# A change to a kernel

A Trainium2 kernel in raw Bass. Each change is traced through the code before it is run; then its result is given, and at the end why.

## The inputs

From the reference program:

~~~python
kernel_name = 'mk_decoder_preln_d1_seqx_r8_2d7449'
~~~

The reference program's inputs, by name, type and shape:

~~~text
x: float32 [2, 256, 512]
ctx_4096: float32 [2, 512, 512]
L0_attn_norm_w: float32 [512]
L0_attn_in_proj_w: float32 [18560, 512]
L0_attn_conv_w: float32 [10240, 4]
L0_attn_conv_b: float32 [10240]
L0_attn_dt_bias: float32 [128]
L0_attn_A_log: float32 [128]
L0_attn_Dp: float32 [128]
L0_attn_gnorm_w: float32 [8192]
L0_attn_out_proj_w: float32 [512, 8192]
L0_xattn_x1_scale: float32 [1]
L0_xattn_x1_zp: float32 [1]
L0_xattn_x2_scale: float32 [1]
L0_xattn_x2_zp: float32 [1]
L0_ffn_W_up: float32 [512, 512]
L0_ffn_gate_w: float32 [4, 512]
L0_ffn_expert_bias: float32 [4]
L0_ffn_lora_A: float32 [4, 8, 512]
L0_ffn_lora_B: float32 [4, 512, 8]
~~~

## The kernel

This version passes the check below. Parts that the changes do not touch are left out, as marked.

~~~python
from contextlib import ExitStack
import numpy as np
import concourse.bass as bass
from concourse import mybir
P = 128
D_MODEL = 512
KT = D_MODEL // P
TOK = 512
BLK = TOK // P
SEQS, SEQ = 2, 256
GROUPS = 8
PAIRS = 8
HEADS = 16
HD = 64
TILES = 2 * PAIRS + 2
CONVS = PAIRS + 2
WRING = 3
LEAD = 2
RING = 4
HALF = PAIRS // 2
TAPS = 4
PAD_TILES = 4
ROW = 32
EPS = 1e-5
MASKED = -1e30
EXPERTS, RANK = 4, 8
LORA = EXPERTS * RANK
ROUND = float(2 ** 23)
MID = 128.0
# ... lines 30 to 32 left out
ACT = mybir.ActivationFunctionType
ALU = mybir.AluOpType
AX_X = mybir.AxisListType.X
CREDIT = 2
O_CREDIT = 2 * BLK
A_CREDIT = BLK
def decoder_program(nc, x, w_in, conv_tab, d_tab, gn_tab, nw_tab, dtb_tab, alog_tab, w_out, ctx_in,
# ... lines 40 to 43 left out
    with ExitStack() as stack:
        def sem(name):
            return stack.enter_context(nc.semaphore(name))
        base = (nc.sbuf_base + 63) // 64 * 64
        top = [base]
        place = {}
        def put(name, shape, dt, at=None):
            size = int(np.prod(shape[1:])) * (2 if dt == BF16 else 4)
            where = top[0] if at is None else at[0]
            t = nc.alloc_sbuf_tensor_at(name, shape, dt, offset=where)
            place[name] = where
            if at is None:
                top[0] = where + (size + 31) // 32 * 32
            else:
                at[0] = where + (size + 31) // 32 * 32
            return t
# ... lines 60 to 65 left out
        ones_r = put("ones_r", [ROW + 2, P], F32R)
        conv_all = put("conv_all", [P, GROUPS, CONVS, TAPS + 1], F32)
        d_all = put("d_all", [P, GROUPS, PAIRS], F32)
        gn_all = put("gn_all", [P, GROUPS, PAIRS], F32)
# ... lines 70 to 72 left out
        dtd_all = put("dtd_all", [P, SEQS, P], F32)
        conv_g = put("conv_g", [P, CONVS, TAPS + 1], F32)
        d_g = put("d_g", [P, PAIRS], F32)
        gn_g = put("gn_g", [P, PAIRS], F32)
# ... lines 77 to 170 left out
        ps_p = [stack.enter_context(nc.psum_tensor(f"ps_p{i}", [P, TOK], F32)) for i in range(2)]
        ps_a = stack.enter_context(nc.psum_tensor("ps_a", [P, 2, TOK], F32))
        ps_t = stack.enter_context(nc.psum_tensor("ps_t", [P, TOK], F32))
        ps_y = stack.enter_context(nc.psum_tensor("ps_y", [P, TOK], F32))
        ps_o = stack.enter_context(nc.psum_tensor("ps_o", [P, TOK], F32))
        ps_x = stack.enter_context(nc.psum_tensor("ps_x", [P, TOK], F32))
# ... lines 177 to 193 left out
        tapped = sem("tapped")
        conved = sem("conved")
        conv_tanh = sem("conv_tanh")
        silu_made = sem("silu_made")
        gate_tanh = sem("gate_tanh")
        gate_made = sem("gate_made")
        conv_tab_set = sem("conv_tab_set")
# ... lines 201 to 212 left out
        state_made = sem("state_made")
        prev_made = sem("prev_made")
        y_made = sem("y_made")
        y1_made = sem("y1_made")
# ... lines 217 to 254 left out
        out_made = sem("out_made")
        def past(eng, s, count):
            if isinstance(count, int) and count < 1:
                return
            eng.wait_ge(s, count)
        def following(g, u, by):
            return (g + (u + by) // PAIRS, (u + by) % PAIRS)
        def exists(last, u, by):
            return not last or u + by < PAIRS
        def run_steps(eng, step):
            for u in range(HALF):
                step(0, u, False, u)
            with eng.Fori(0, GROUPS - 1) as g:
                for u in range(HALF, PAIRS):
                    step(g, u, False, None)
                for u in range(HALF):
                    step(g + 1, u, False, None)
            for u in range(HALF, PAIRS):
                step(GROUPS - 1, u, True, None)
        def projects(u, last, first):
            return exists(last, u, LEAD) and (first is None or u + LEAD >= RING)
        def finishes(u, last, first):
            return exists(last, u, LEAD - 1) and (first is None or u - 1 + LEAD >= RING)
        def hid_tile(u):
            return 2 + 2 * u
        def gate_tile(u):
            return 3 + 2 * u
        def conv_of(t):
            return t if t < 2 else 1 + t // 2
        def free_slot(g, u):
            return O_CREDIT + 2 * BLK * g - (BLK if u < HALF else 0)
        def turn_bank(k):
            return ps_t if k % 2 == 0 else ps_y
        def turn_bank_bf(k):
            return turn_bank(k)[:, 0:TOK // 2].bitcast(BF16)
# ... lines 290 to 292 left out
        def _(sp):
            def load_w(p, t):
                past(sp, w_lo_made, TILES * p + t - WRING + 1)
                sp.dma_start(w_raw[:, t % WRING, :],
                             w_in[bass.ds(TILES * p + t, 1)].rearrange("o p d -> p (o d)")
                             ).then_inc(w_in_s[t % WRING], 16)
            def load_wo(g, u):
                past(sp, wo_lo_made, CREDIT + PAIRS * g + u - 1)
                sp.dma_start(wo_raw[:, u % 2, :],
                             w_out[bass.ds(PAIRS * g + u, 1)].rearrange("o p d -> p (o d)")
                             ).then_inc(wo_in_s[u % 2], 16)
            def load_rows(g, u):
                past(sp, acs_spread, PAIRS * g + u - 1)
                for h in range(2):
                    sp.dma_start(rows[ROW * h:ROW * h + 2, u % 2, :].bitcast(F32),
                                 acs_rows[:, bass.ds(PAIRS * g + u, 1), h].rearrange("s o t -> s (o t)")
                                 ).then_inc(rows_in[u % 2], 16)
# ... lines 310 to 333 left out
            load_wo(0, 1)
            def step(g, u, last, first):
                if exists(last, u, 2):
                    load_rows(*following(g, u, 2))
                if projects(u, last, first):
                    load_w(*weights_ahead(g, u, 0))
                if exists(last, u, 2):
                    load_wo(*following(g, u, 2))
                if projects(u, last, first):
                    load_w(*weights_ahead(g, u, 1))
                    if u == 5 and not last or u == 6:
                        load_w(*weights_ahead(g, u, 2))
            def weights_ahead(g, u, i):
                p, v = following(g, u, LEAD)
                t = hid_tile(v) + i - (1 if u == 6 else 0)
                return p, t + 5
            run_steps(sp, step)
# ... lines 351 to 365 left out
        def _(pool):
# ... lines 367 to 384 left out
            def c_decayed(g, u):
                if u == 0:
                    pool.wait_ge(c_copied, g + 1)
                pool.wait_ge(e_made, PAIRS * g + u + 1)
                pool.wait_ge(y_made, CREDIT + PAIRS * g + u - 1)
                for h in range(2):
                    ins = nc.gpsimd.tensor_tensor(c_dec[:, u % 2, h], eacs[:, u % 2, h], c_cur[:], ALU.mult)
                ins.then_inc(cdec_made, 1)
            def low_part(g, u):
                pool.wait_ge(y_hi_made, PAIRS * g + u + 1)
                pool.wait_ge(o_made, free_slot(g, u))
                nc.gpsimd.tensor_tensor(y_lo[:, u, :], yg[:, u % 2, :], y_hi[:, u, :].bitcast(F32),
                                        ALU.subtract).then_inc(y_lo_made, 1)
            def norm(g):
                pool.wait_ge(ss_kept, g + 1)
                pool.wait_ge(o_added, A_CREDIT + 2 * BLK * g)
                nc.gpsimd.tensor_tensor(rstd_g[:], ss_g[:], half_f[:], ALU.pow).then_inc(rstd_made, 1)
            c_decayed(0, 0)
            def step(g, u, last, first):
                if exists(last, u, 1):
                    c_decayed(*following(g, u, 1))
                low_part(g, u)
                if u == 0 and first is None:
                    norm(g - 1)
            run_steps(pool, step)
# ... lines 410 to 416 left out
        def _(act):
            act.sem_inc(ysq_made, CREDIT)
            act.sem_inc(prev_made, CREDIT)
            act.wait_ge(tabs_in, 16 * 7)
            nc.scalar.activation(neg_a[:], alog[:], ACT.Exp).then_inc(act_pre, 1)
            act.wait_ge(wdt_in, 16)
            nc.scalar.activation(wdt_hi[:], wdt_raw[:], ACT.Copy).then_inc(act_pre, 1)
            def hi_part(p, t):
                act.wait_ge(w_in_s[t % WRING], 96 * p + 16 * (t // WRING + 1))
                past(act, proj_made, TILES * p + t - WRING + 1)
                nc.scalar.activation(w_hi[:, t % WRING, :], w_raw[:, t % WRING, :],
                                     ACT.Copy).then_inc(w_hi_made, 1)
            hi_part(0, 0)
            hi_part(0, 1)
            for k in range(KT):
                act.wait_ge(pe_pre, k + 1)
# ... lines 433 to 438 left out
            def tap(p, t):
                i = conv_of(t)
                act.wait_ge(proj_made, TILES * p + t + 1)
                past(act, silu_made, CONVS * p + i - 1)
                nc.scalar.activation(cacc[:, i % 2].rearrange("c b t -> c (b t)"), ps_p[t % 2][:],
                                     ACT.Identity, bias=conv_g[:, i, TAPS:TAPS + 1],
                                     scale=conv_g[:, i, TAPS - 1:TAPS]).then_inc(tapped, 1)
            def tanh_conv(p, t):
                i = conv_of(t)
                act.wait_ge(conved, 3 * (CONVS * p + i) + 3)
                nc.scalar.activation(th[:, i % 2, :], cacc[:, i % 2].rearrange("c b t -> c (b t)"),
                                     ACT.Tanh).then_inc(conv_tanh, 1)
            def tanh_gate(p, u):
                act.wait_ge(proj_made, TILES * p + gate_tile(u) + 1)
                past(act, gate_made, PAIRS * p + u)
                nc.scalar.activation(thg[:], ps_p[1][:], ACT.Tanh, scale=0.5).then_inc(gate_tanh, 1)
            def exp_rows(g, u):
                act.wait_ge(acs_spread, PAIRS * g + u + 1)
                act.wait_ge(cdec_made, CREDIT + PAIRS * g + u - 1)
                nc.scalar.activation(
                    eacs[:, u % 2], ps_a[:].rearrange("n h (b c i) -> n h b c i", b=SEQS, c=2)[:, :, :, 1, :],
                    ACT.Exp).then_inc(e_made, 1)
            def exp_decay(g, u):
                if u == 0:
                    act.wait_ge(head_tabs, g + 1)
                act.wait_ge(acs_masked, PAIRS * g + u + 1)
                act.wait_ge(y_made, CREDIT + PAIRS * g + u - 1)
                for h in range(2):
                    for b in range(BLK):
                        ins = nc.scalar.activation(
                            decay[:, u % 2, h, b * P:(b + 1) * P], ps_a[:, h, b * P:(b + 1) * P], ACT.Exp,
                            bias=nacs_g[:, b, 2 * u + h:2 * u + h + 1])
                ins.then_inc(l_made, 1)
            def keep_state(g, u):
                act.wait_ge(state_made, CREDIT + PAIRS * g + u + 1)
                act.wait_ge(y_made, CREDIT + PAIRS * g + u - 1)
                nc.scalar.copy(prev[:, u % 2], ps_x[:, 0:2 * P].rearrange("n (b c) -> n b c", b=SEQS)
                               ).then_inc(prev_made, 1)
            def high_and_square(g, u):
                act.wait_ge(yg_made, PAIRS * g + u + 1)
                act.wait_ge(o_made, free_slot(g, u))
                nc.scalar.activation(y_hi[:, u, :], yg[:, u % 2, :], ACT.Copy).then_inc(y_hi_made, 1)
                act.wait_ge(ysum_made, CREDIT + PAIRS * g + u - 1)
                nc.scalar.activation(ysq[:, u % 2, :], yg[:, u % 2, :], ACT.Square).then_inc(ysq_made, 1)
            def hi_part_out(g, u):
                if u == 0:
                    act.wait_ge(out_tab_set, g + 1)
                act.wait_ge(wo_in_s[u % 2], 64 * g + 16 * (u // 2 + 1))
                act.wait_ge(o_made, free_slot(g, u))
                nc.scalar.activation(wo_hi[:, u, :], wo_raw[:, u % 2, :], ACT.Copy,
                                     scale=gn_g[:, u:u + 1]).then_inc(wo_hi_made, 1)
            def keep_bc(g):
                act.wait_ge(b_turned, g + 1)
                past(act, state_made, CREDIT + PAIRS * g)
                nc.scalar.copy(b_tok[:], ps_t[:, 0:2 * P].rearrange("n (b c) -> n b c", b=SEQS)
                               ).then_inc(btok_made, 1)
                act.wait_ge(silu_made, CONVS * g + 2)
                act.wait_ge(cdec_made, CREDIT + PAIRS * g)
                nc.scalar.copy(c_cur[:], c_t[:].rearrange("n (b c i) -> n b c i", b=SEQS, c=2)[:, :, 1, :]
                               ).then_inc(c_copied, 1)
            def keep_half(g, b):
                act.wait_ge(o_made, O_CREDIT + 2 * BLK * g + b + 1)
                nc.scalar.copy(o_part[:, b, :], ps_o[:]).then_inc(o_kept, 1)
            for t in (0, 1):
                act.wait_ge(conv_tab_set, 1)
                hi_part(0, t + 2)
                tap(0, t)
                tanh_conv(0, t)
            act.wait_ge(vec_pre, V_ACS)
            for b in range(SEQS):
                nc.scalar.activation(dtd_h[:, b, :], acs_h[:, 2 * b * P:(2 * b + 1) * P], ACT.Exp,
                                     scale=-1.0, bias=acs_h[:, (2 * b + 1) * P - 1:(2 * b + 1) * P]
                                     ).then_inc(act_pre, 1)
            hi_part(0, 4)
            tap(0, 2)
            hi_part(0, 5)
            tanh_conv(0, 2)
            tanh_gate(0, 0)
            act.wait_ge(pe_pre, PE_ACS_T)
            nc.scalar.activation(nacs_all[:].rearrange("t b h -> t (b h)"), ps_y[:], ACT.Copy,
                                 scale=-1.0).then_inc(act_pre, 1)
            keep_bc(0)
            exp_rows(0, 0)
            exp_decay(0, 0)
            for u in range(1, RING):
                hi_part(0, hid_tile(u) + 2)
                tap(0, hid_tile(u))
                hi_part(0, hid_tile(u) + 3)
                if u == 1:
                    keep_state(0, 0)
                tanh_conv(0, hid_tile(u))
                tanh_gate(0, u)
            def step(g, u, last, first):
                near = exists(last, u, 1)
                ahead = projects(u, last, first)
                p, v = following(g, u, LEAD)
                nxt = following(g, u, 1)
                if near:
                    exp_rows(*nxt)
                hi_part_out(g, u)
                if u == 6 and ahead:
                    hi_part(p, 3)
                if ahead:
                    hi_part(p, hid_tile(v) + 2)
                if near:
                    exp_decay(*nxt)
                high_and_square(g, u)
                if u == 7 and near:
                    keep_bc(nxt[0])
                if u == 6 and ahead:
                    tap(p, 1)
                    tanh_conv(p, 1)
                if ahead:
                    tap(p, hid_tile(v))
                if near:
                    keep_state(*nxt)
                if ahead:
                    hi_part(p, hid_tile(v) + 3)
                    tanh_conv(p, hid_tile(v))
                if u >= HALF:
                    keep_half(g, u - HALF)
                if ahead:
                    tanh_gate(p, v)
                if u == 5 and not last:
                    hi_part(g + 1, 2)
                    act.wait_ge(conv_tab_set, g + 2)
                    tap(g + 1, 0)
                    tanh_conv(g + 1, 0)
            run_steps(act, step)
            for s in range(SEQS):
                for k in range(KT):
                    act.wait_ge(lvl1_turned, KT * s + k + 1)
                    nc.scalar.copy(lvl1_t[:, k, 2 * s * P:2 * (s + 1) * P],
                                   turn_bank_bf(k)[:, 0:2 * P]).then_inc(lvl1_kept, 1)
            for s in range(SEQS):
                for k in range(KT):
                    act.wait_ge(n_turned, KT * s + k + 1)
                    nc.scalar.copy(n_tt[:, k, 2 * s * P:2 * (s + 1) * P],
                                   turn_bank(k)[:, 0:2 * P]).then_inc(n_kept, 1)
        @block.tensor
        def _(pe):
            pe.sem_inc(y_made, CREDIT)
            pe.sem_inc(state_made, CREDIT)
            pe.sem_inc(o_made, O_CREDIT)
            pe.sem_inc(ss_summed, 1)
            def three(bank, stat_hi, stat_lo, mov_hi, mov_lo, first, last):
                nc.tensor.matmul(bank, stat_hi, mov_hi, start=first, stop=False)
                nc.tensor.matmul(bank, stat_lo, mov_hi, start=False, stop=False)
                return nc.tensor.matmul(bank, stat_hi, mov_lo, start=False, stop=last)
            pe.wait_ge(pool_pre, G_CONST)
            for k in range(KT):
                if k >= 2:
                    pe.wait_ge(vec_pre, V_HLO + k - 2)
                for b in range(BLK):
                    if k == 0:
                        pe.wait_ge(vec_pre, V_HS + b)
                    ins = nc.tensor.transpose(turn_bank(k)[:, b * P:(b + 1) * P],
# ... lines 596 to 603 left out
            def project(p, t):
                pe.wait_ge(w_lo_made, TILES * p + t + 1)
                if t == 0:
                    past(pe, conved, 3 * CONVS * p)
                elif t == 1:
                    past(pe, gate_made, PAIRS * p)
                elif t == 2:
                    past(pe, conved, 3 * (CONVS * p + 1))
                elif t == 3:
                    past(pe, conved, 3 * (CONVS * p + 2))
                elif t % 2 == 0:
                    pe.wait_ge(conved, 3 * (CONVS * p + conv_of(t)))
                else:
                    pe.wait_ge(gate_made, PAIRS * p + t // 2 - 1)
                s = t % WRING
# ... lines 619 to 623 left out
            def turn_hid(g, u):
                past(pe, hcd_made, PAIRS * g + u)
                if u == 0:
                    pe.wait_ge(btok_made, g + 1)
                pe.wait_ge(silu_made, CONVS * g + 2 + u + 1)
                for b in range(BLK):
                    ins = nc.tensor.transpose(ps_t[:, b * P:(b + 1) * P],
                                              hid[:, u % RING, b * P:(b + 1) * P], ident[:])
                ins.then_inc(hid_turned, 1)
            def spread(g, u):
                pe.wait_ge(rows_in[u % 2], 32 * HALF * g + 32 * (u // 2 + 1))
                past(pe, l_made, PAIRS * g + u)
                for h in range(2):
                    r = slice(ROW * h, ROW * h + 2)
                    ins = nc.tensor.matmul(ps_a[:, h, :], ones_r[r, :], rows[r, u % 2, :], start=True, stop=True)
                ins.then_inc(acs_spread, 1)
            def add_mask(g, u):
                pe.wait_ge(e_made, PAIRS * g + u + 1)
                for h in range(2):
                    ins = nc.tensor.matmul(ps_a[:, h, :], ident_bf[:],
                                           mask_bf[:].rearrange("j b i -> j (b i)"),
                                           start=False, stop=True, skip_group_check=True)
                ins.then_inc(acs_masked, 1)
            def states(g, u):
                pe.wait_ge(hcd_made, PAIRS * g + u + 1)
                if u == 0:
                    pe.wait_ge(cb_kept, g + 1)
                    pe.wait_ge(btok_made, g + 1)
                else:
                    pe.wait_ge(prev_made, CREDIT + PAIRS * g + u)
                if u == 2:
                    past(pe, ss_kept, g)
                for b in range(SEQS):
                    ins = nc.tensor.matmul(ps_x[:, b * P:(b + 1) * P], b_tok[:, b, :],
                                           hcd[:, u % 2, b, :], start=True, stop=True)
                ins.then_inc(state_made, 1)
            def scan(g, u):
                pe.wait_ge(m_made, PAIRS * g + u + 1)
                pe.wait_ge(hc_made, PAIRS * g + u + 1)
                pe.wait_ge(prev_made, CREDIT + PAIRS * g + u + 1)
                pe.wait_ge(cdec_made, CREDIT + PAIRS * g + u + 1)
                past(pe, y1_made, PAIRS * g + u)
                r = u % 2
                for b in range(BLK):
                    for h in range(2):
                        ch = slice(h * HD, (h + 1) * HD)
                        dst = ps_y[ch, b * P:(b + 1) * P]
                        ins = nc.tensor.matmul(dst, hc[:, r, b, ch], decay[:, r, h, b * P:(b + 1) * P],
                                               start=True, stop=(b % 2 == 0))
                    if b % 2 == 1:
                        for h in range(2):
                            ch = slice(h * HD, (h + 1) * HD)
                            dst = ps_y[ch, b * P:(b + 1) * P]
                            ins = nc.tensor.matmul(dst, prev[:, r, b // 2, ch], c_dec[:, r, h, b // 2, :],
                                                   start=False, stop=True)
                ins.then_inc(y_made, 1)
            def group_products(g):
                pe.wait_ge(silu_made, CONVS * g + 2)
                past(pe, hcd_made, PAIRS * g)
                for b in range(SEQS):
                    ins = nc.tensor.transpose(ps_t[:, b * P:(b + 1) * P],
                                              b_t[:, 2 * b * P:(2 * b + 1) * P], ident[:])
                ins.then_inc(b_turned, 1)
                past(pe, prev_made, CREDIT + PAIRS * g)
                for b in range(BLK):
                    ins = nc.tensor.matmul(ps_x[:, b * P:(b + 1) * P], b_t[:, b * P:(b + 1) * P],
                                           c_t[:, b * P:(b + 1) * P], start=True, stop=True)
                ins.then_inc(cb_made, 1)
            def sum_squares(g):
                pe.wait_ge(ysum_made, CREDIT + PAIRS * g + PAIRS)
                if not (isinstance(g, int) and g == last_group):
                    pe.wait_ge(prev_made, CREDIT + PAIRS * g + PAIRS + 2)
                for b in range(BLK):
                    ins = nc.tensor.matmul(ps_x[:, b:b + 1], ysum[:, b * P:(b + 1) * P], ones_f[:, 0:1],
                                           start=True, stop=True)
                ins.then_inc(ss_summed, 1)
            def out_half(g, half, b):
                if b == 0:
                    pe.wait_ge(y_lo_made, CREDIT + PAIRS * g + HALF * (half + 1))
                    pe.wait_ge(wo_lo_made, CREDIT + PAIRS * g + HALF * (half + 1))
                if half == 0 and b == 0:
                    pe.wait_ge(o_added, A_CREDIT + 2 * BLK * g)
                elif half == 0 or b == 0:
                    pe.wait_ge(o_kept, BLK * g + (b if half == 0 else BLK))
                else:
                    pe.wait_ge(o_added, A_CREDIT + 2 * BLK * g + 2 * b - 1)
                t = slice(b * P, (b + 1) * P)
                for u in range(HALF * half, HALF * (half + 1)):
                    ins = three(ps_o[:], y_hi[:, u, t], y_lo[:, u, t], wo_hi[:, u, :], wo_lo[:, u, :],
                                u % HALF == 0, u % HALF == HALF - 1)
                ins.then_inc(o_made, 1)
            for t in range(4):
                project(0, t)
            pe.wait_ge(vec_pre, V_ACS)
            for b in range(BLK):
                ins = nc.tensor.transpose(ps_y[:, b * P:(b + 1) * P], acs_h[:, b * P:(b + 1) * P], ident[:])
            ins.then_inc(pe_pre, 1)
            for b in range(BLK):
                ins = nc.tensor.transpose(ps_t[:, b * P:(b + 1) * P], dt_h[:, b * P:(b + 1) * P], ident[:])
            ins.then_inc(pe_pre, 1)
            pe.wait_ge(vec_pre, V_DTD)
            for b in range(SEQS):
                ins = nc.tensor.transpose(ps_x[:, b * P:(b + 1) * P], dtd_h[:, b, :], ident[:])
            ins.then_inc(pe_pre, 1)
            pe.wait_ge(vec_pre, V_TOK)
            group_products(0)
            turn_hid(0, 0)
            spread(0, 0)
            project(0, 4)
            add_mask(0, 0)
            states(0, 0)
            for t in range(5, 2 + 2 * RING):
                project(0, t)
            def step(g, u, last, first):
                near = exists(last, u, 1)
                ahead = projects(u, last, first)
                p, v = following(g, u, LEAD)
                nxt = following(g, u, 1)
                if near:
                    spread(*nxt)
                scan(g, u)
                if near:
                    add_mask(*nxt)
                if u == 7 and near:
                    group_products(nxt[0])
                elif near:
                    turn_hid(*nxt)
                if u == 6 and ahead:
                    project(p, 1)
                if ahead:
                    project(p, hid_tile(v))
                if u == 7 and near:
                    turn_hid(*nxt)
                elif near:
                    states(*nxt)
                if u == 0 and first is None:
                    sum_squares(g - 1)
                if u >= HALF:
                    out_half(g, 0, u - HALF)
                elif first is None:
                    out_half(g - 1, 1, u)
                if u == 7 and near:
                    states(*nxt)
                if ahead:
                    project(p, gate_tile(v))
                if u == 5 and not last:
                    project(g + 1, 0)
            run_steps(pe, step)
            for s in range(SEQS):
                pe.wait_ge(lvl2_made, s + 1)
                for k in range(KT):
                    ins = nc.tensor.matmul(ps_p[s][:], ones_bf[:], lvl2[:, s, k, :], start=(k == 0),
                                           stop=(k == KT - 1))
                ins.then_inc(col_summed, 1)
            sum_squares(last_group)
            for b in range(BLK):
                out_half(last_group, 1, b)
            for s in range(SEQS):
                for k in range(KT):
                    past(pe, lvl1_kept, KT * s + k - 1)
                    for b in (2 * s, 2 * s + 1):
                        if k == 0:
                            pe.wait_ge(lvl1_made, b + 1)
                        ins = nc.tensor.transpose(turn_bank_bf(k)[:, b % 2 * P:(b % 2 + 1) * P],
                                                  lvl1[:, b, k * P:(k + 1) * P], ident_bf[:])
                    ins.then_inc(lvl1_turned, 1)
# ... lines 790 to 810 left out
            for s in range(SEQS):
                blocks = (2 * s, 2 * s + 1)
                for k in range(KT):
                    past(pe, n_kept, KT * s + k - 1)
                    for b in blocks:
                        if k == 0:
# ... lines 817 to 820 left out
                if s == 0:
                    pe.wait_ge(ffn_in, 48)
                    pe.wait_ge(rows_kept, 2)
                else:
                    pe.wait_ge(z_kept, 1)
                pe.wait_ge(n_kept, KT * (s + 1))
# ... lines 827 to 846 left out
        def _(dve):
            pre = [0]
            def mark(ins):
                ins.then_inc(vec_pre, 1)
                pre[0] += 1
                return pre[0]
# ... lines 853 to 859 left out
                dve.wait_ge(vec_pre, b + 1)
                mark(nc.vector.bn_aggr(mv[:, b, :], stats[:, b, :]))
            dve.wait_ge(vec_pre, pre[0])
            n = mark(nc.vector.tensor_scalar_add(var_e[:], mv[:, :, 1], EPS))
            assert n == V_VAR
            dve.wait_ge(act_pre, 2)
            n = mark(nc.vector.tensor_tensor(wdt_lo[:], wdt_raw[:], wdt_hi[:].bitcast(F32), ALU.subtract))
            assert n == V_WDT
            mark(nc.vector.tensor_scalar_mul(neg_a[:], neg_a[:], -1.0))
            dve.wait_ge(pool_pre, G_CONST + 1)
            mark(nc.vector.tensor_tensor(both[:], rstd_t[:], rstd_t[:], ALU.mult))
            dve.wait_ge(vec_pre, pre[0])
            mark(nc.vector.tensor_tensor(both[:], both[:], mv[:, :, 1], ALU.mult))
            dve.wait_ge(vec_pre, pre[0])
            n = mark(nc.vector.tensor_scalar_add(ms_e[:], both[:], EPS))
            assert n == V_MS
            for b in range(BLK):
                mark(nc.vector.tensor_scalar(acc[:, b, :], xt[:, b, :], mv[:, b, 0:1], rstd_t[:, b:b + 1],
                                             ALU.subtract, ALU.mult))
            dve.wait_ge(pool_pre, G_CONST + 2)
            for b in range(BLK):
                dve.wait_ge(vec_pre, V_MS + 1 + b)
                n = mark(nc.vector.tensor_scalar(hs[:, b, :], acc[:, b, :], rms[:, b:b + 1], None, ALU.mult))
                assert n == V_HS + b
            n = mark(nc.vector.tensor_copy(ones_r[:], one_row[0:ROW + 2, :]))
            dve.wait_ge(tabs_in, 16 * 7)
            mark(nc.vector.tensor_scalar_mul(conv_all[:], conv_all[:], 0.5))
            dve.wait_ge(vec_pre, pre[0])
            def conv_table(p):
                nc.vector.tensor_copy(conv_g[:], conv_all[:, bass.ds(p, 1)].rearrange(
                    "c o u k -> c (o u) k")).then_inc(conv_tab_set, 1)
                dve.wait_ge(conv_tab_set, p + 1)
            conv_table(0)
            def lo_part(p, t):
                dve.wait_ge(w_hi_made, TILES * p + t + 1)
                s = t % WRING
                nc.vector.tensor_tensor(w_lo[:, s, :], w_raw[:, s, :], w_hi[:, s, :].bitcast(F32),
                                        ALU.subtract).then_inc(w_lo_made, 1)
            lo_part(0, 0)
            lo_part(0, 1)
            for k in range(KT):
                dve.wait_ge(act_pre, 3 + k)
                n = mark(nc.vector.scalar_tensor_tensor(
                    out=h_lo[:, k, :], in0=turn_bank(k)[:], scalar=nw[:, k:k + 1],
                    in1=h_hi[:, k, :].bitcast(F32), op0=ALU.mult, op1=ALU.subtract))
                assert n == V_HLO + k
            dve.wait_ge(pe_pre, 5)
            n = mark(nc.vector.tensor_scalar(dtx[:], ps_x[:], dtb[:, 0:1], None, ALU.add))
            assert n == V_DTX
            for b in range(SEQS):
                mark(nc.vector.tensor_tensor(acc[:, b, :], acc[:, b, :], xt[:, b, :], ALU.add))
            dve.wait_ge(act_pre, 8)
            mark(nc.vector.tensor_scalar_add(poly[:], ex[:], 2.0))
            dve.wait_ge(vec_pre, pre[0])
            mark(nc.vector.reciprocal(zz[:, 1, :], poly[:]))
            dve.wait_ge(vec_pre, pre[0])
            mark(nc.vector.tensor_tensor(zz[:, 0, :], ex[:], zz[:, 1, :], ALU.mult))
            dve.wait_ge(vec_pre, pre[0])
            mark(nc.vector.tensor_tensor(zz[:, 1, :], zz[:, 0, :], zz[:, 0, :], ALU.mult))
# ... lines 919 to 931 left out
            dve.wait_ge(vec_pre, pre[0])
            mark(nc.vector.tensor_scalar(ac_h[:], dt_h[:], neg_a[:, 0:1], None, ALU.mult))
            dve.wait_ge(vec_pre, pre[0])
            for b in range(BLK):
# ... lines 936 to 943 left out
            assert n == V_ACS_SPLIT, n
            def conv(p, t):
                i = conv_of(t)
                c = CONVS * p + i
                dve.wait_ge(tapped, c + 1)
                src = ps_p[t % 2][:].rearrange("c (b t) -> c b t", b=SEQS)
                for j in range(1, TAPS):
                    if j > 1:
                        dve.wait_ge(conved, 3 * c + j - 1)
                    dst = cacc[:, i % 2, :, j:SEQ]
                    nc.vector.scalar_tensor_tensor(
                        out=dst, in0=src[:, :, 0:SEQ - j], scalar=conv_g[:, i, TAPS - 1 - j:TAPS - j],
                        in1=dst, op0=ALU.mult, op1=ALU.add).then_inc(conved, 1)
            def silu(p, t):
                i = conv_of(t)
                dve.wait_ge(conv_tanh, CONVS * p + i + 1)
                dst = hid[:, (i - 2) % RING, :] if i >= 2 else (b_t, c_t)[i][:]
                if i == 1:
                    past(dve, c_copied, p)
                nc.vector.scalar_tensor_tensor(
                    out=dst, in0=th[:, i % 2, :], scalar=1.0, in1=cacc[:, i % 2].rearrange("c b t -> c (b t)"),
                    op0=ALU.add, op1=ALU.mult).then_inc(silu_made, 1)
            def silu_gate(p, u):
                dve.wait_ge(gate_tanh, PAIRS * p + u + 1)
                nc.vector.scalar_tensor_tensor(out=gate[:, u % RING, :], in0=thg[:], scalar=1.0,
                                               in1=ps_p[1][:], op0=ALU.add,
                                               op1=ALU.mult).then_inc(gate_made, 1)
            def tokens_hid(g, u):
                dve.wait_ge(hid_turned, PAIRS * g + u + 1)
                dve.wait_ge(y_made, CREDIT + PAIRS * g + u - 1)
                src = ps_t[:].rearrange("t (b h c) -> t b h c", b=BLK, h=2)
                heads = slice(2 * u, 2 * u + 2)
                nc.vector.tensor_tensor(
                    hc[:, u % 2].rearrange("t b (h c) -> t b h c", h=2), src,
                    dt_g[:, :, heads].unsqueeze(3).to_broadcast([P, BLK, 2, HD]), ALU.mult
                ).then_inc(hc_made, 1)
                dve.wait_ge(state_made, CREDIT + PAIRS * g + u - 1)
                nc.vector.tensor_tensor(
                    hcd[:, u % 2].rearrange("t b (h c) -> t b h c", h=2), src[:, 0:BLK:2],
                    dtd_g[:, :, heads].unsqueeze(3).to_broadcast([P, SEQS, 2, HD]), ALU.mult
                ).then_inc(hcd_made, 1)
            def mix(g, u):
                dve.wait_ge(l_made, PAIRS * g + u + 1)
                if u == 0:
                    dve.wait_ge(cb_kept, g + 1)
                m = decay[:, u % 2]
                nc.vector.tensor_tensor(m, m, cb[:].rearrange("j b i -> j (b i)").unsqueeze(1).to_broadcast(
                    [P, 2, TOK]), ALU.mult).then_inc(m_made, 1)
            def gated(g, u):
                dve.wait_ge(y_made, CREDIT + PAIRS * g + u + 1)
                nc.vector.scalar_tensor_tensor(out=y1[:], in0=hid[:, u % RING, :], scalar=d_g[:, u:u + 1],
                                               in1=ps_y[:], op0=ALU.mult, op1=ALU.add).then_inc(y1_made, 1)
                dve.wait_ge(y1_made, PAIRS * g + u + 1)
                dve.wait_ge(ysq_made, CREDIT + PAIRS * g + u - 1)
                dve.wait_ge(y_lo_made, CREDIT + PAIRS * g + u - 1)
                nc.vector.tensor_tensor(yg[:, u % 2, :], y1[:], gate[:, u % RING, :],
                                        ALU.mult).then_inc(yg_made, 1)
            def add_squares(g, u):
                dve.wait_ge(ysq_made, CREDIT + PAIRS * g + u + 1)
                if u == 0:
                    dve.wait_ge(ss_summed, g + 1)
                    ins = nc.vector.tensor_copy(ysum[:], ysq[:, 0, :])
                else:
                    dve.wait_ge(ysum_made, CREDIT + PAIRS * g + u)
                    ins = nc.vector.tensor_tensor(ysum[:], ysum[:], ysq[:, u % 2, :], ALU.add)
                ins.then_inc(ysum_made, 1)
            def lo_part_out(g, u):
                dve.wait_ge(wo_hi_made, PAIRS * g + u + 1)
                nc.vector.scalar_tensor_tensor(
                    out=wo_lo[:, u, :], in0=wo_raw[:, u % 2, :], scalar=gn_g[:, u:u + 1],
                    in1=wo_hi[:, u, :].bitcast(F32), op0=ALU.mult, op1=ALU.subtract
                ).then_inc(wo_lo_made, 1)
            def keep_squares(g):
                dve.wait_ge(ss_summed, g + 2)
                nc.vector.tensor_scalar(ss_g[:], ps_x[:, 0:BLK], 1.0 / (PAIRS * P), 4 * EPS, ALU.mult,
                                        ALU.add).then_inc(ss_kept, 1)
            def add_out(g, b):
                if b == 0:
                    dve.wait_ge(rstd_made, g + 1)
                dve.wait_ge(o_made, O_CREDIT + 2 * BLK * g + BLK + b + 1)
                nc.vector.tensor_tensor(o_part[:, b, :], ps_o[:], o_part[:, b, :], ALU.add
                                        ).then_inc(o_added, 1)
                dve.wait_ge(o_added, A_CREDIT + 2 * BLK * g + 2 * b + 1)
                nc.vector.scalar_tensor_tensor(
                    out=acc[:, b, :], in0=o_part[:, b, :], scalar=rstd_g[:, b:b + 1],
                    in1=acc[:, b, :], op0=ALU.mult, op1=ALU.add).then_inc(o_added, 1)
            def keep_cb(g):
                dve.wait_ge(cb_made, g + 1)
                nc.vector.tensor_copy(cb[:].rearrange("j b i -> j (b i)"), ps_x[:]).then_inc(cb_kept, 1)
            def head_tables(g):
                h = bass.ds(HEADS * g, HEADS)
                nc.vector.tensor_copy(nacs_g[:], nacs_all[:, :, h])
                nc.vector.tensor_copy(dt_g[:], dt_all[:, :, h])
                nc.vector.tensor_copy(dtd_g[:], dtd_all[:, :, h]).then_inc(head_tabs, 1)
                dve.wait_ge(head_tabs, g + 1)
            def out_tables(g):
                past(dve, y1_made, PAIRS * g)
                dve.wait_ge(wo_lo_made, CREDIT + PAIRS * g)
                nc.vector.tensor_copy(d_g[:], d_all[:, bass.ds(g, 1)].rearrange("c o u -> c (o u)"))
                nc.vector.tensor_copy(gn_g[:], gn_all[:, bass.ds(g, 1)].rearrange("c o u -> c (o u)")
                                      ).then_inc(out_tab_set, 1)
                dve.wait_ge(out_tab_set, g + 1)
            for t in (0, 1):
                lo_part(0, t + 2)
                conv(0, t)
                silu(0, t)
            lo_part(0, 4)
            dve.wait_ge(act_pre, 10)
            n = mark(nc.vector.tensor_tensor(
                dtd_h[:], dtd_h[:], dt_h[:].rearrange("h (b c t) -> h b c t", b=SEQS, c=2)[:, :, 0, :],
                ALU.mult))
            assert n == V_DTD, n
            conv(0, 2)
            lo_part(0, 5)
            silu(0, 2)
            dve.wait_ge(pe_pre, 7)
            mark(nc.vector.tensor_copy(dt_all[:].rearrange("t b h -> t (b h)"), ps_t[:]))
# ... lines 1061 to 1063 left out
            dve.wait_ge(vec_pre, pre[0])
            n = mark(nc.vector.tensor_copy(ones_f[:, 1:2], ones_f[:, 0:1]))
            assert n == V_TOK, n
            head_tables(0)
            silu_gate(0, 0)
            keep_cb(0)
            tokens_hid(0, 0)
            mix(0, 0)
            for b in range(SEQS, BLK):
                mark(nc.vector.tensor_tensor(acc[:, b, :], acc[:, b, :], xt[:, b, :], ALU.add))
            for u in range(1, RING):
                lo_part(0, hid_tile(u) + 2)
                conv(0, hid_tile(u))
                lo_part(0, hid_tile(u) + 3)
                silu(0, hid_tile(u))
                silu_gate(0, u)
            def step(g, u, last, first):
                near = exists(last, u, 1)
                ahead = projects(u, last, first)
                p, v = following(g, u, LEAD)
                nxt = following(g, u, 1)
                if u == 7 and near:
                    head_tables(nxt[0])
                if finishes(u, last, first):
                    if u == 7:
                        silu(nxt[0], 1)
                    silu(nxt[0], hid_tile(nxt[1]))
                    silu_gate(*nxt)
                if u == 6 and not last:
                    silu(g + 1, 0)
                if u == 0:
                    out_tables(g)
                lo_part_out(g, u)
                if u == 6 and ahead:
                    lo_part(p, 3)
                if ahead:
                    lo_part(p, hid_tile(v) + 2)
                gated(g, u)
                if u == 7 and near:
                    keep_cb(nxt[0])
                elif near:
                    tokens_hid(*nxt)
                if near:
                    mix(*nxt)
                if u == 6 and ahead:
                    conv(p, 1)
                if ahead:
                    conv(p, hid_tile(v))
                add_squares(g, u)
                if u == 7 and near:
                    tokens_hid(*nxt)
                if ahead:
                    lo_part(p, hid_tile(v) + 3)
                if u == 0 and first is None:
                    keep_squares(g - 1)
                if u < HALF and first is None:
                    add_out(g - 1, u)
                if u == 5 and not last:
                    lo_part(g + 1, 2)
                    conv_table(g + 1)
                    conv(g + 1, 0)
                if last and u >= 6:
                    context_levels(u - 6)
            done = [0]
            def note(ins):
                ins.then_inc(vec_chain, 1)
                done[0] += 1
            def chain():
                dve.wait_ge(vec_chain, done[0])
            def context_levels(s):
                if s == 0:
                    scales()
                dve.wait_ge(ctx_in[s], 16)
                v = ctx_raw[:, s]
                note(nc.vector.tensor_scalar(v, v, inv[:, 1:2], cst[:, 3:4], ALU.mult, ALU.add))
                chain()
                note(nc.vector.tensor_scalar(v, v, 0.0, 255.0, ALU.max, ALU.min))
                chain()
                nc.vector.tensor_scalar(lvl2[:, s], v, ROUND, -(ROUND + MID), ALU.add, ALU.add
                                        ).then_inc(lvl2_made, 1)
            def scales():
                dve.wait_ge(proj_made, TILES * GROUPS)
                dve.wait_ge(w_lo_made, TILES * GROUPS + 2)
                dve.wait_ge(w_in_s[(TILES * GROUPS + 4) % WRING], 16 * ((TILES * GROUPS + 4) // WRING + 1))
                dve.wait_ge(w_in_s[(TILES * GROUPS + 3) % WRING], 16 * ((TILES * GROUPS + 3) // WRING + 1))
                dve.wait_ge(w_in_s[(TILES * GROUPS + 2) % WRING], 16 * ((TILES * GROUPS + 2) // WRING + 1))
                note(nc.vector.memset(ones_bf[:], 1.0))
                note(nc.vector.reciprocal(inv[:, 0:1], cst[:, 0:1]))
                note(nc.vector.reciprocal(inv[:, 1:2], cst[:, 2:3]))
                note(nc.vector.tensor_scalar(shift[:, 0:1], cst[:, 1:2], -1.0, MID, ALU.mult, ALU.add))
# ... lines 1154 to 1167 left out
            assert done[0] == C_COL, done[0]
            keep_squares(last_group)
            def variances(s):
                pair = (2 * s, 2 * s + 1)
                for b in pair:
                    note(nc.vector.bn_stats(stats[:, b, :], acc[:, b, :]))
                chain()
                for b in pair:
                    note(nc.vector.bn_aggr(mv[:, b, :], stats[:, b, :]))
                chain()
                nc.vector.tensor_scalar_add(var_e[:, 2 * s:2 * s + 2], mv[:, 2 * s:2 * s + 2, 1], EPS
                                            ).then_inc(var_set, 1)
# ... lines 1180 to 1203 left out
            for s in range(SEQS):
                pair = (2 * s, 2 * s + 1)
                dve.wait_ge(row_summed, s + 1)
                nc.vector.tensor_scalar(rsum[:, 2 * s:2 * s + 2], ps_x[:, 2 * s:2 * s + 2], s12[:, 2:3], None,
                                        ALU.mult).then_inc(rows_kept, 1)
                dve.wait_ge(rows_kept, s + 1)
# ... lines 1210 to 1263 left out
G_CONST = 9
V_VAR = 2 * BLK + 1
V_WDT = V_VAR + 1
V_MS = V_WDT + 4
V_HS = V_MS + BLK + 1
V_HLO = V_HS + BLK + 2
V_DTX = V_HLO + KT
V_ACS = V_DTX + 2 + 5 + 6 + 4 + BLK
V_ACS_SPLIT = V_ACS + 2
V_DTD = V_ACS_SPLIT + 1
V_TOK = V_DTD + 3
PE_ACS_T = 6
C_COL = 9 + 2 * SEQS + SEQS
def kernel(**inputs):
# ... lines 1278 to 1291 left out
    w_in = np.concatenate([w_in, np.zeros((PAD_TILES, P, D_MODEL), w_in.dtype)])
    conv = np.concatenate([a["L0_attn_conv_w"], a["L0_attn_conv_b"][:, None]], axis=1)
    hid_c = conv[:d_inner].reshape(GROUPS, PAIRS, P, TAPS + 1)
    bc_c = conv[d_inner:].reshape(2, GROUPS, 1, P, TAPS + 1)
    conv_tab = np.concatenate([bc_c[0], bc_c[1], hid_c], axis=1).transpose(2, 0, 1, 3)
    arrays = {
# ... lines 1298 to 1316 left out
    for name, value in arrays.items():
        value = np.ascontiguousarray(value)
        feeds["in_" + name] = value
        args.append(nc.dram_tensor("in_" + name, value.shape, F32, kind="ExternalInput").ap())
    acs_rows = nc.dram_tensor("acs_rows", (2, GROUPS * PAIRS, 2, TOK), F32, kind="Internal").ap()
    out = nc.dram_tensor("out", a["x"].shape, F32, kind="ExternalOutput").ap()
# ... lines 1323 to 1326 left out
~~~

## The check

Each version is built for the chip and then run in the instruction-level simulator with its race detector on. The run must end, and the outputs must be finite and agree with the reference within bounds. A version can fail by a data race, a semaphore race, a deadlock, NaN or inf, wrong values, a read of memory that it has not written, or a refusal by the build. The simulator fills memory that was never written with NaN and refuses most reads of bytes that still belong to an earlier tile.

## Change 1, to the kernel above

~~~diff
--- before.py
+++ after.py
@@ -536,34 +536,37 @@
                 if near:
                     exp_rows(*nxt)
                 hi_part_out(g, u)
-                if u == 6 and ahead:
-                    hi_part(p, 3)
                 if ahead:
-                    hi_part(p, hid_tile(v) + 2)
+                    hi_part(p, hid_tile(v) + 2 if u != 6 else 3)
+                if u == 6 and not last:
+                    tanh_conv(g + 1, 0)
                 if near:
                     exp_decay(*nxt)
-                high_and_square(g, u)
                 if u == 7 and near:
                     keep_bc(nxt[0])
+                high_and_square(g, u)
                 if u == 6 and ahead:
                     tap(p, 1)
-                    tanh_conv(p, 1)
+                    hi_part(p, 4)
                 if ahead:
                     tap(p, hid_tile(v))
-                if near:
+                if near and u != 7:
                     keep_state(*nxt)
+                if u == 6 and ahead:
+                    tanh_conv(p, 1)
                 if ahead:
                     hi_part(p, hid_tile(v) + 3)
                     tanh_conv(p, hid_tile(v))
                 if u >= HALF:
                     keep_half(g, u - HALF)
+                if near and u == 7:
+                    keep_state(*nxt)
                 if ahead:
                     tanh_gate(p, v)
                 if u == 5 and not last:
                     hi_part(g + 1, 2)
                     act.wait_ge(conv_tab_set, g + 2)
                     tap(g + 1, 0)
-                    tanh_conv(g + 1, 0)
             run_steps(act, step)
             for s in range(SEQS):
                 for k in range(KT):
@@ -651,7 +654,7 @@
                     pe.wait_ge(btok_made, g + 1)
                 else:
                     pe.wait_ge(prev_made, CREDIT + PAIRS * g + u)
-                if u == 2:
+                if u == 1:
                     past(pe, ss_kept, g)
                 for b in range(SEQS):
                     ins = nc.tensor.matmul(ps_x[:, b * P:(b + 1) * P], b_tok[:, b, :],
@@ -692,7 +695,7 @@
             def sum_squares(g):
                 pe.wait_ge(ysum_made, CREDIT + PAIRS * g + PAIRS)
                 if not (isinstance(g, int) and g == last_group):
-                    pe.wait_ge(prev_made, CREDIT + PAIRS * g + PAIRS + 2)
+                    pe.wait_ge(prev_made, CREDIT + PAIRS * g + PAIRS + 1)
                 for b in range(BLK):
                     ins = nc.tensor.matmul(ps_x[:, b:b + 1], ysum[:, b * P:(b + 1) * P], ones_f[:, 0:1],
                                            start=True, stop=True)
@@ -744,6 +747,8 @@
                 scan(g, u)
                 if near:
                     add_mask(*nxt)
+                if u == 0 and first is None:
+                    sum_squares(g - 1)
                 if u == 7 and near:
                     group_products(nxt[0])
                 elif near:
@@ -756,8 +761,6 @@
                     turn_hid(*nxt)
                 elif near:
                     states(*nxt)
-                if u == 0 and first is None:
-                    sum_squares(g - 1)
                 if u >= HALF:
                     out_half(g, 0, u - HALF)
                 elif first is None:
@@ -886,6 +889,7 @@
             mark(nc.vector.tensor_scalar_mul(conv_all[:], conv_all[:], 0.5))
             dve.wait_ge(vec_pre, pre[0])
             def conv_table(p):
+                past(dve, conved, 3 * CONVS * p)
                 nc.vector.tensor_copy(conv_g[:], conv_all[:, bass.ds(p, 1)].rearrange(
                     "c o u k -> c (o u) k")).then_inc(conv_tab_set, 1)
                 dve.wait_ge(conv_tab_set, p + 1)
@@ -1090,38 +1094,38 @@
                     silu(nxt[0], hid_tile(nxt[1]))
                     silu_gate(*nxt)
                 if u == 6 and not last:
-                    silu(g + 1, 0)
+                    lo_part(g + 1, 2)
+                    conv(g + 1, 0)
                 if u == 0:
                     out_tables(g)
                 lo_part_out(g, u)
-                if u == 6 and ahead:
-                    lo_part(p, 3)
                 if ahead:
-                    lo_part(p, hid_tile(v) + 2)
+                    lo_part(p, hid_tile(v) + 2 if u != 6 else 3)
                 gated(g, u)
+                if u == 0 and first is None:
+                    keep_squares(g - 1)
                 if u == 7 and near:
                     keep_cb(nxt[0])
                 elif near:
                     tokens_hid(*nxt)
+                if u == 6 and not last:
+                    silu(g + 1, 0)
                 if near:
                     mix(*nxt)
+                if u == 7 and near:
+                    tokens_hid(*nxt)
                 if u == 6 and ahead:
                     conv(p, 1)
+                    lo_part(p, 4)
                 if ahead:
                     conv(p, hid_tile(v))
                 add_squares(g, u)
-                if u == 7 and near:
-                    tokens_hid(*nxt)
                 if ahead:
                     lo_part(p, hid_tile(v) + 3)
-                if u == 0 and first is None:
-                    keep_squares(g - 1)
                 if u < HALF and first is None:
                     add_out(g - 1, u)
                 if u == 5 and not last:
-                    lo_part(g + 1, 2)
                     conv_table(g + 1)
-                    conv(g + 1, 0)
                 if last and u >= 6:
                     context_levels(u - 6)
             done = [0]
~~~

### Trace

1. Hunks in diff order.
- ACT `step`: at u=6 `hi_part(p, 4)` moves behind `tap(p, 1)`. `tanh_conv(g + 1, 0)` moves from the end of u=5 into u=6. `keep_bc` goes ahead of `high_and_square`. At u=6 `tanh_conv(p, 1)` comes after `keep_state`; at u=7 `keep_state` comes after `keep_half`. Buffers: w_hi, cacc, th, prev, b_tok, c_cur.
- PE `states`: the ss_kept wait moves from u=2 to u=1.
- `sum_squares`: the prev_made threshold drops by one.
- PE `step`: `sum_squares(g - 1)` now precedes `turn_hid` and `states(g,1)`; bank ps_x.
- DVE `conv_table`: a wait on conved is added.
- DVE `step`: `lo_part(g+1,2)` and `conv(g+1,0)` move to u=6, `silu(g+1,0)` goes behind `tokens_hid`, `lo_part(p,4)` behind `conv(p,1)`, `tokens_hid(g+1,0)` ahead of `conv`, and `keep_squares` behind `gated`.

2. Are the weight sequences still monotone? With p=g+1, step 5 issues ACT `hi_part(g,18)`, `(g,19)`, `(g+1,2)`; step 6 issues 3, 4, 5; step 7 issues 6, 7. DVE issues 18, 19 in step 5, then 2, 3, 4, 5 in step 6. The expression parses as `(hid_tile(v) + 2) if u != 6 else 3`, giving 3. Counts in w_hi_made and w_lo_made keep their meaning. `hi_part(p,4)` reuses slot 1 after proj_made >= 18p+2, so tile 1 is projected; that tile is projected in PE step 6 before anything needing tile 4. Closed.

3. Do the SP loads stall? SP step 5 loads tiles 3, 4, 5 of p. Tile 5 waits for w_lo_made 18p+3, now produced at the start of DVE step 6. That needs `hi_part(g+1,2)` at the end of ACT step 5, whose raw tile was loaded in SP step 4. Behind it SP has rows for (g+1,0), first used in PE step 7, and tile 6, used in ACT step 7. wo(g,7) and tile 3 are issued ahead of it. Tile 7 waits for `lo_part(p,4)`, which DVE reaches in step 6 after `conv(p,1)`. No cycle.

4. Step 6, engines against each other. DVE starts with `silu(g,16)` and `silu_gate(g,7)`, both fed by ACT step 5. `conv(g+1,0)` waits for the tap at the end of ACT step 5, which needs `project(g+1,0)` from PE step 5 and conv_tab_set g+2 from DVE step 5. ACT `tanh_conv(g+1,0)` waits for conved 30p+3, from that conv. ACT `exp_decay(g,7)` needs add_mask(7), behind scan(6), which needs mix(6) and keep_state(6) of step 5. `gated(6)` needs lo_part 3, fed by the earlier `hi_part(p,3)`. This chain moves forward.

5. Does `tap(p,2)` hang on the later silu? It waits for silu_made 10p+1, namely `silu(g+1,0)`. DVE reaches that after `tokens_hid(g,7)`, which needs hid_turned from PE `turn_hid(g,7)`; that waits for silu_made 10g+10 and hcd_made 8g+7, both already available. Then `mix(7)`, whose l_made is already issued on ACT, and `conv(p,1)`, whose tap needs only silu_made 10g+10 and `project(p,1)`. PE `project(p,2)` needs conv(p,0). `tanh_conv(p,1)` follows conv(p,1). Closed.

6. Are cacc and th safe? Indices modulo 2: tap 10p (half 0) waited for silu 10p-2; tap 10p+1 (half 1) for silu 10p-1; tap 10p+2 for silu 10p. tanh writes follow those waits on the same ACT queue, so no th half is overwritten before its silu has completed. Bank ps_p[1]: `project(p,1)` waits for gate_made 8p, `project(p,3)` for conved 30p+6. Bank ps_p[0]: `project(p,2)` waits for conved 30p+3. These still cover moved readers.

7. conv_g overwrite: `conv_table(g+1)` at the end of DVE step 5 waits for conved 30(g+1), the last old conv. That conv waited for tapped, so the ACT bias and scale reads are complete too. For p=0 the count is integer 0 and `past` returns. `conv_table` then waits for its own copy, and conv(g+1,0) follows. Closed.

8. Step 7. ACT: exp_rows(p,0), hi_part_out(7), hi_part(p,6) with proj_made 18p+4, exp_decay(p,0), keep_bc(p), high_and_square(7). keep_bc waits for b_turned p+1; PE `group_products(p)` comes after scan(7) and needs silu_made 10p+2, first in DVE step 7. It also waits for state_made CREDIT+8p, protecting b_tok, and cdec_made CREDIT+8p, from Pool step 6. None needs high_and_square(7): gated(7) waits for ysq only up to pair 5. Pool low_part(7) sits behind c_decayed(p,0), which keep_bc releases. Closed.

9. Does the earlier `tokens_hid(p,0)` block DVE? It needs `turn_hid(p,0)`, behind `project(p,4)`. That project needs w_lo_made 18p+5 and conved 30p+9, both from step 6, and not conv(p,4). `turn_hid` needs btok_made p+1, reached on ACT after l_made(p,0). DVE then runs conv(p,4), whose tap ACT issues later. hc and hcd reuse stays under the y_made and state_made waits.

10. `keep_state(p,0)` after `keep_half(g,3)`: PE issues out_half(g,0,3) before states(p,0), so the order matches. The ACT work between waits for tile 4's conv and tile projections, none of which needs prev. States(p,0) is covered by cb_kept p+1 before ps_x is rewritten.

11. `sum_squares(g-1)` in step 0: threshold CREDIT+8(g-1)+9 = CREDIT+8g+1, exactly keep_state(g,0). The states in ps_x have therefore been copied out, and states(g,1) has not been issued. ysum_made comes from add_squares(g-1,7). Columns 0:4 are then written. `states(g,1)` waits for ss_kept g, the increment of `keep_squares(g-1)`, before overwriting them. keep_squares waits for ss_summed g+1, matching one credit plus g sums, and precedes tokens_hid(g,1) on DVE.

12. Could step 0 form a cycle? keep_squares follows gated(g,0), which needs scan(g,0), issued on PE before sum_squares. sum_squares needs ACT and DVE step 7 only. PE then runs turn_hid(1), and states(1) receives hcd after tokens_hid. add_squares(g,0) overwrites ysum only after ss_summed g+1. ss_g was read by norm(g-2), whose rstd_made DVE waited for in add_out(g-2,0). Closed.

13. Ends: the prologue has `first` set, so no sum_squares, and `past(pe, ss_kept, 0)` is void. First loop trip: g+1=1 waits for ss_kept 1, produced in that half. In the last group at u=6 and 7 `ahead` and `not last` are false, so both engines skip the moved calls; `near and u != 7` keeps keep_state(7) at u=6. Final `sum_squares(last_group)` is unchanged. `project` is partly left out; its printed waits suffice here.

14. Forecast: every reordered pair keeps its producer ahead and every changed threshold names the right event. The riskiest access is the earlier write of ps_x by `sum_squares`, closed by prev_made `+ PAIRS + 1` before and ss_kept at `u == 1` after. A pass is expected.

Verdict before the run: it passes the check (chance of passing: 92 in 100).

### Result

The version passed the check.

## Why change 1 passed

A near version failed with a data race:

~~~text
RaceCondition: Single-core race (core 0)
WRITE(conv_g_63) without proper synchronization with prior op READ(conv_g_63) which is DVE instruction #174, but this WRITE is only synchronized with DVE instructions through #173.
[cut]
~~~

From that version to this one:

~~~diff
--- before.py
+++ after.py
@@ -890,4 +890,5 @@
             dve.wait_ge(vec_pre, pre[0])
             def conv_table(p):
+                past(dve, conved, 3 * CONVS * p)
                 nc.vector.tensor_copy(conv_g[:], conv_all[:, bass.ds(p, 1)].rearrange(
                     "c o u k -> c (o u) k")).then_inc(conv_tab_set, 1)
~~~

The easiest place to break is the rewrite of `conv_g` at the end of step 5. `conv_table(g + 1)` overwrites it on DVE, and the last readers are the three tap instructions of `conv(g, 16)`, earlier in the same step.

In the kernel before the change, `lo_part(g + 1, 2)` stood directly ahead of `conv_table(g + 1)`. It waited for `w_hi_made` from ACT's `hi_part(g + 1, 2)`. ACT issued that after `tanh_conv(g, 16)`, whose wait on `conved` covers all three taps. That indirect chain ordered the reads before the overwrite.

The change moves `lo_part` to step 6. The last wait left in step 5 ahead of the overwrite, that of `lo_part(g, 19)`, answers a `hi_part` that ACT issues before `tanh_conv(g, 16)`, so it proves nothing about the last tap. `past(dve, conved, 3 * CONVS * p)` restores the order directly: with p = g + 1 it asks for 30(g + 1), the increment of the last tap.

The near version lacks only this line. Its message reports a WRITE of `conv_g` ordered through DVE #173 but not after the READ #174. Likely #174 is the tap with j = 3 and #173 the tap with j = 2, which j = 3 waits for. The rule comes from the message: the checker wants proper synchronization, such as a wait, even between two DVE instructions when the later one overwrites what the earlier one reads.

On a chip. No chip run of this version is shown, and a pass in the simulator leaves that open.

The trace in hindsight. The forecast was right. Step 7 decided the case: it recounted the `conved` threshold as 30(g + 1), the last old conv, and also covered ACT's bias and scale reads through `tapped`. It did not say that the moved `lo_part` had carried the old protection, so it closed the risk without showing why the added wait is needed. Step 14 named `ps_x` as the riskiest access, where the near run points at `conv_g`; the bounds of step 11, `prev_made` CREDIT + 8g + 1 and `ss_kept` g, recount correctly. The pass settles in the simulator the deadlock doubts of steps 3 to 5, 8 to 10 and 12. Step 13 leaned partly on `project`, of which some lines are left out.

To carry over. When a call containing a wait is moved past a table overwrite on the same engine, check which earlier reads that wait ordered indirectly, and find the wait that now covers the last of them.
